# A change to a kernel

A Trainium2 kernel in Tile for eight cores. Each change is traced through the code before it is run; then its result is given, and at the end why.

## The inputs

From the reference program:

~~~python
kernel_name = 'mk_xattn_ffn_d1_seqx_r4_dd884b'
~~~

The reference program's inputs, by name, type and shape, before any split over the cores:

~~~text
x: bfloat16 [16, 100, 256]
ctx_1024: bfloat16 [16, 361, 256]
mask_Bx1x1xS2_ff1: bfloat16 [16, 1, 1, 361]
L0_xattn_wq: bfloat16 [256, 256]
L0_xattn_bq: bfloat16 [256]
L0_xattn_wk: bfloat16 [256, 256]
L0_xattn_bk: bfloat16 [256]
L0_xattn_wv: bfloat16 [256, 256]
L0_xattn_bv: bfloat16 [256]
L0_xattn_wo: bfloat16 [256, 256]
L0_xattn_bo: bfloat16 [256]
L0_ffn_norm_g: bfloat16 [256]
L0_ffn_norm_b: bfloat16 [256]
L0_ffn_slot_g: bfloat16 [256]
L0_ffn_slot_b: bfloat16 [256]
L0_ffn_scale: bfloat16 [1]
L0_ffn_slot_embeds: bfloat16 [16, 64, 256]
L0_ffn_Wg: bfloat16 [16, 256, 512]
L0_ffn_bg: bfloat16 [16, 512]
L0_ffn_Wu: bfloat16 [16, 256, 512]
L0_ffn_bu: bfloat16 [16, 512]
L0_ffn_Wd: bfloat16 [16, 512, 256]
L0_ffn_bd: bfloat16 [16, 256]
~~~

## The kernel

This version passes the check below. Lines that stand in the diff are not repeated here, as marked.

~~~python
from concourse import mybir, bass
from concourse.masks import make_identity
from concourse.libnrt import (
    PhysicalAddress,
    get_dma_mask_from_physical,
    logical_to_physical_core_id,
)
BF = mybir.dt.bfloat16
F32 = mybir.dt.float32
I32 = mybir.dt.int32
ACT = mybir.ActivationFunctionType
ALU = mybir.AluOpType
AX = mybir.AxisListType
ENG = mybir.EngineType
CORES = ("core_a", "core_b", "hbm")
def input_shard_spec():
    return {
# ... lines 18 to 29 stand in the diff
    x, ctx, mask = ins["x"], ins["ctx_1024"], ins["mask_Bx1x1xS2_ff1"]
# ... lines 31 to 112 stand in the diff
        xn2 = cp.tile([N, B, D], BF, name="xn2")
        xhT = cp.tile([128, B, 2, N], BF, name="xhT")
        Ebn = cp.tile([N, E, B, SL], BF, name="Ebn")
        rs_ = cp.tile([N, B, 2], F32, name="rs_")
# ... lines 117 to 129 stand in the diff
            nc.vector.tensor_scalar(out=vv[:P, :n], in0=mv[:P, :n, 1], scalar1=eps_a, scalar2=eps_b, op0=ALU.mult, op1=ALU.add)
            nc.gpsimd.tensor_tensor(out=rs[:P, :n], in0=vv[:P, :n], in1=nhalf[:P, :n], op=ALU.pow)
# ... lines 132 to 141 stand in the diff
            def logits(self, m):
                b, hf = self.b, self.hf
# ... lines 144 to 151 stand in the diff
                nc.tensor.matmul(self.lt, ident[:], self.nmx[:].rearrange("p (t o) -> p t o", o=1).broadcast_to([128, 4, N]),
                                 start=False, stop=True, skip_group_check=True)
                self.DT = rp.tile([128, 4, N], BF, name="DT", bufs=4)
                nc.scalar.activation(out=self.DT[:], in_=self.lt, func=ACT.Exp)
            def norm(self):
                cs = rp.tile([128, 4], F32, name="cs")
                cr = rp.tile([128, 4], F32, name="cr")
                nc.vector.tensor_reduce(out=cs[:], in_=self.DT[:], axis=AX.X, op=ALU.add)
                nc.vector.reciprocal(cr[:], cs[:])
                nc.vector.tensor_tensor(out=self.DT[:], in0=self.DT[:], in1=cr[:].rearrange("p (t o) -> p t o", o=1).broadcast_to([128, 4, N]), op=ALU.mult)
            def flip(self, m, eng):
                for t in range(4):
                    nc.tensor.transpose(m[:N, t * 128:(t + 1) * 128], self.DT[:, t, :], ident[:])
                self.Dn = rp.tile([N, 512], BF, name="Dn", bufs=4)
                eng(self.Dn[:], m[:N, 0:512])
            def slots(self, m, k, eng):
                b, hf = self.b, self.hf
                nc.tensor.matmul(m[:], xn2[:, b, k * 128:(k + 1) * 128], self.Dn[:], start=True, stop=True)
                dst = sT[:, k, hf * 8:hf * 8 + 8, b * SL:(b + 1) * SL]
                src = m[:].rearrange("p (e s) -> p e s", e=8)
                if eng is nc.scalar:
# ... lines 173 to 276 stand in the diff
                        nc.vector.tensor_tensor(out=dg[:], in0=ident[:N, 0:N].rearrange("p (o q) -> p o q", o=1).broadcast_to([N, 8, N]),
                                                in1=nm[:, gg * 8:gg * 8 + 8].rearrange("p (h o) -> p h o", o=1).broadcast_to([N, 8, N]), op=ALU.mult)
                        for t, (k0, kn) in enumerate(KT):
                            s = s_tile()
                            for r in range(2):
                                nc.tensor.matmul(s[:kn, r, 0:4 * N], KTt[64 * r:64 * r + 64, b, gg, k0:k0 + kn],
                                                 qbd[64 * r:64 * r + 64, gg, b, :, :], start=True, stop=False)
# ... lines 284 to 297 stand in the diff
                nc.vector.tensor_tensor(out=on[:, b, :].rearrange("p (h c) -> p h c", h=H), in0=ov[:, :, 0:HD],
                                        in1=rz[:].rearrange("p (h o) -> p h o", o=1).broadcast_to([N, H, HD]), op=ALU.mult)
            def wo(b):
                m = m_tile(BF)
                mo = m[:].rearrange("p (k c) -> p k c", k=2)
                for k in range(2):
                    nc.tensor.transpose(mo[:, k, 0:N], on[:, b, k * 128:(k + 1) * 128], ident[:N, :N])
                vcopy(ot[:, b, :, :], mo[:, :, 0:N])
                m = m_tile()
                for k in range(2):
                    nc.tensor.matmul(m[:N, 0:D], ot[:, b, k, :], w_sb["wo"][:, k, :], start=k == 0, stop=False)
                nc.tensor.matmul(m[:N, 0:D], ones_row[:, 0:N], rows[:, 3, :], start=False, stop=True)
                nc.vector.tensor_tensor(out=x1[:, b, :], in0=m[:N, 0:D], in1=x_sb[:, b, :], op=ALU.add)
            def ln2(b):
                mv, rs = ln_stats(x1[:, b:b + 1, :], 1, 1.0 + EPS, EPS * EPS, f"x1{b}")
                ln_apply(nc.vector, xn2[:, b, :], x1[:, b, :], mv, rs, 0, N)
                m = m_tile(BF)
# ... lines 315 to 404 stand in the diff
                pu = m_tile()
                for c in range(4):
                    for k in range(2):
                        nc.tensor.matmul(pg[:, c * 128:(c + 1) * 128], wg_sb[e][:, k, c * 128:(c + 1) * 128], sT[:, k, e, :], start=k == 0, stop=k == 1)
                for c in range(4):
                    for k in range(2):
                        nc.tensor.matmul(pu[:, c * 128:(c + 1) * 128], wu_sb[e][:, k, c * 128:(c + 1) * 128], sT[:, k, e, :], start=k == 0, stop=k == 1)
                ga[e] = rp.tile([128, 4, 128], BF, name="ga", bufs=3)
                hT[e] = rp.tile([128, 4, 128], BF, name="hT", bufs=3)
                for c in range(4):
                    nc.scalar.activation(out=ga[e][:, c, :], in_=pg[:, c * 128:(c + 1) * 128], func=ACT.Gelu, bias=bcol[:, e * 4 + c:e * 4 + c + 1])
                for c in range(4):
                    nc.vector.scalar_tensor_tensor(out=hT[e][:, c, :], in0=pu[:, c * 128:(c + 1) * 128], scalar=bcol[:, 64 + e * 4 + c:64 + e * 4 + c + 1],
                                                   in1=ga[e][:, c, :], op0=ALU.add, op1=ALU.mult)
            def down(e):
                po = m_tile()
                for c in range(4):
                    nc.tensor.matmul(po[:, 0:D], hT[e][:, c, :], wd_sb[e][:, c, :], start=c == 0, stop=c == 3)
                eo[e] = rp.tile([128, D], BF, name="eo", bufs=4)
                nc.vector.tensor_tensor(out=eo[e][:], in0=po[:, 0:D], in1=bd_bc[:, e, :], op=ALU.add)
# ... lines 425 to 453 stand in the diff
            nc.vector.reciprocal(ry[:], ry[:])
            for b in range(B):
                nc.vector.scalar_tensor_tensor(out=mine[:, b, :], in0=y[:N, b, 0:D], scalar=ry[:, b:b + 1], in1=x1[:, b, :], op0=ALU.mult, op1=ALU.add)
        ov = out[:, :, :].rearrange("(r b) n d -> n r b d", b=B)
        with tc.collective(replica_groups=[list(range(8))], shared_outs=[every[:]], sems=1) as cc:
            (recv,) = cc.sems
            for arm in tc.SwitchCoreId([ENG.Pool], n=256):
                rank = arm.logical % 8
                base = arm.logical - rank
                phys = [logical_to_physical_core_id(base + r, arm.node_id_4) for r in range(8)]
                masks = [get_dma_mask_from_physical(p, phys[0]) for p in phys]
                if rank:
                    pa = PhysicalAddress.from_phys(phys[0])
                    cc.remote_dma(every[:, rank, :], mine[:].rearrange("p b d -> p (b d)"), remote_sem=recv,
                                  pid=pa.pnc, routing_id=pa.rid, dma_engine_mask=masks[rank])
                else:
                    cc.wait_entry_barrier(synchronizes=[every[:]])
                    cc.wait_inc(recv, sum(bin(m).count("1") for m in masks[1:]), acquire=[every[:]])
        nc.sync.dma_start(out=ov[:, 0, :, :], in_=mine[:])
        nc.sync.dma_start(out=ov[:, 1:8, :, :], in_=every[:, 1:8, :].rearrange("p r (b d) -> p r b d", b=B))
~~~

## The check

Each version is built for the chip and then run in the instruction-level simulator with its race detector on. The run must end, and the outputs must be finite and agree with the reference within bounds. A version can fail by a data race, a semaphore race, a deadlock, NaN or inf, wrong values, a read of memory that it has not written, or a refusal by the build. The simulator fills memory that was never written with NaN and refuses most reads of bytes that still belong to an earlier tile. Tile gives a tile its slot at its first write; tiles of one tag take their slots in the order in which the code first writes them, while other ready work may be reordered; a deadlock over slots is found when the kernel is built.

## Change 1, to the kernel above

~~~diff
--- before.py
+++ after.py
@@ -18,12 +18,14 @@
         "x": (CORES, None, None),
         "ctx_1024": (CORES, None, None),
         "mask_Bx1x1xS2_ff1": (CORES, None, None, None),
+        "L0_ffn_slot_embeds": (CORES, None, None),
     }
 B, N, D, S2, H, HD = 2, 100, 256, 361, 16, 16
 E, SL, F = 16, 64, 512
 KT = [(0, 128), (128, 128), (256, 105)]
 EPS = 1e-5
 LIM = 280.0
+NW = 14
 def kernel(tc, ins, outs):
     nc = tc.nc
     out = outs[0]
@@ -31,82 +33,82 @@
     g = lambda n: ins["L0_" + n]
     with tc.sbuf_pool(name="cst", bufs=1) as cp, tc.sbuf_pool(name="rot", bufs=2) as rp:
         ident = cp.tile([128, 128], BF, name="ident")
-        make_identity(nc, ident[:])
+        with tc.high_priority():
+            make_identity(nc, ident[:])
+        ones = cp.tile([128, 128], BF, name="ones")
+        nc.vector.memset(ones[:], 1.0)
+        ones_row = ones[0:1, :]
+        nhalf = cp.tile([128, 2], F32, name="nhalf")
+        nc.vector.memset(nhalf[:], -0.5)
+        warm = cp.tile([1, 2], F32, name="warm")
+        mrow = cp.tile([1, B, 384], BF, name="mrow")
+        nc.vector.memset(mrow[:, :, S2:], 0.0)
         x_sb = cp.tile([N, B, D], BF, name="x_sb")
         ctx_sb = cp.tile([128, B, 3, D], BF, name="ctx_sb")
         w_sb = {nm: cp.tile([128, 2, D], BF, name=nm + "_sb") for nm in ("wk", "wq", "wv", "wo")}
+        se_sb = cp.tile([128, 1, D], BF, name="se_sb")
+        rows = cp.tile([1, 4, D], BF, name="rows")
+        vrow = cp.tile([8, 128], BF, name="vrow")
+        sc_row = cp.tile([1, 1], BF, name="sc_row")
+        brow = cp.tile([128, 128], BF, name="brow")
+        row = lambda nm: g(nm)[:].rearrange("(o d) -> o d", o=1)
         def ld_w(nm):
             nc.sync.dma_start(out=w_sb[nm][:], in_=g("xattn_" + nm)[:, :].rearrange("(k p) d -> p k d", p=128))
         def ld_ctx(b):
             nc.sync.dma_start(out=ctx_sb[:, b, 0:2, :], in_=ctx[b, 0:256, :].rearrange("(t p) d -> p t d", p=128))
-        def ld_ctx_tail(b):
-            nc.scalar.dma_start(out=ctx_sb[0:105, b, 2, :], in_=ctx[b, 256:361, :])
-        rows = cp.tile([1, 4, D], BF, name="rows")
-        mrow = cp.tile([B, S2], BF, name="mrow")
-        mbc = cp.tile([128, B, S2], BF, name="mbc")
-        row = lambda nm: g(nm)[:].rearrange("(o d) -> o d", o=1)
         nc.sync.dma_start(out=x_sb[:], in_=x[:, :, :].rearrange("b n d -> n b d"))
         ld_ctx(0)
-        ld_ctx_tail(0)
+        nc.scalar.dma_start(out=ctx_sb[0:105, 0, 2, :], in_=ctx[0, 256:361, :])
         ld_w("wk")
         nc.scalar.dma_start(out=rows[:, 0, :], in_=row("xattn_bk"))
+        ld_w("wq")
+        nc.scalar.dma_start(out=mrow[:, :, 0:S2], in_=mask[:, :, 0, :].rearrange("b o s -> o b s"))
         nc.scalar.dma_start(out=rows[:, 1, :], in_=row("xattn_bq"))
-        ld_w("wq")
-        nc.scalar.dma_start(out=mrow[:], in_=mask[:, 0, 0, :])
-        nc.scalar.dma_start(out=mbc[:], in_=mask[:, :, 0, :].rearrange("b o s -> o b s").broadcast_to([128, B, S2]))
+        nc.sync.dma_start(out=se_sb[:, 0, :], in_=g("ffn_slot_embeds")[:, :, :].rearrange("e s d -> (e s) d"))
         ld_w("wv")
-        nc.scalar.dma_start(out=rows[:, 2, :], in_=row("xattn_bv"))
         ld_ctx(1)
-        ld_ctx_tail(1)
+        nc.sync.dma_start(out=ctx_sb[0:105, 1, 2, :], in_=ctx[1, 256:361, :])
         ld_w("wo")
-        nc.scalar.dma_start(out=rows[:, 3, :], in_=row("xattn_bo"))
-        vrow = cp.tile([16, 128], BF, name="vrow")
-        for i, nm in enumerate(["ffn_norm_g", "ffn_norm_b", "ffn_slot_g", "ffn_slot_b"]):
+        for i, nm in enumerate(["ffn_slot_g", "ffn_slot_b", "ffn_norm_g", "ffn_norm_b"]):
             nc.gpsimd.dma_start(out=vrow[2 * i:2 * i + 2, :], in_=g(nm)[:].rearrange("(k p) -> k p", p=128))
-        sc_row = cp.tile([1, 1], BF, name="sc_row")
         nc.gpsimd.dma_start(out=sc_row[:], in_=g("ffn_scale")[:].rearrange("(o d) -> o d", o=1))
-        brow = cp.tile([128, 128], BF, name="brow")
+        nc.gpsimd.dma_start(out=rows[:, 2, :], in_=row("xattn_bv"))
+        nc.gpsimd.dma_start(out=rows[:, 3, :], in_=row("xattn_bo"))
         nc.gpsimd.dma_start(out=brow[0:64, :], in_=g("ffn_bg")[:, :].rearrange("e (c p) -> (e c) p", p=128))
         nc.gpsimd.dma_start(out=brow[64:128, :], in_=g("ffn_bu")[:, :].rearrange("e (c p) -> (e c) p", p=128))
-        se_sb = cp.tile([128, 8, D], BF, name="se_sb")
-        nc.sync.dma_start(out=se_sb[:], in_=g("ffn_slot_embeds")[:, :, :].rearrange("e s d -> (e s) d").rearrange("(t p) d -> p t d", p=128))
         bd_bc = cp.tile([128, E, D], BF, name="bd_bc")
         wg_sb, wu_sb, wd_sb = [], [], []
-        for e in range(E):
-            t1 = cp.tile([128, 2, F], BF, tag="wg", bufs=13, name="wg")
-            t2 = cp.tile([128, 2, F], BF, tag="wu", bufs=13, name="wu")
-            t3 = cp.tile([128, 4, D], BF, tag="wd", bufs=13, name="wd")
-            nc.sync.dma_start(out=t1[:], in_=g("ffn_Wg")[e].rearrange("(k p) f -> p k f", p=128))
-            nc.sync.dma_start(out=t2[:], in_=g("ffn_Wu")[e].rearrange("(k p) f -> p k f", p=128))
-            nc.sync.dma_start(out=t3[:], in_=g("ffn_Wd")[e].rearrange("(c p) o -> p c o", p=128))
-            wg_sb.append(t1); wu_sb.append(t2); wd_sb.append(t3)
-            if e in (1, 3, 5, 7):
-                q = 2 * (e - 1)
-                nc.sync.dma_start(out=bd_bc[:, q:q + 4, :], in_=g("ffn_bd")[q:q + 4, :].rearrange("(o e) d -> o e d", o=1).broadcast_to([128, 4, D]))
-        ones = cp.tile([128, 128], BF, name="ones")
-        nc.vector.memset(ones[:], 1.0)
-        ones_row = ones[0:1, :]
-        nhalf = cp.tile([128, 8], F32, name="nhalf")
-        nc.vector.memset(nhalf[:], -0.5)
+        def ld_experts():
+            for e in range(E):
+                t1 = cp.tile([128, 2, F], BF, tag="wg", bufs=NW, name="wg")
+                t2 = cp.tile([128, 2, F], BF, tag="wu", bufs=NW, name="wu")
+                t3 = cp.tile([128, 4, D], BF, tag="wd", bufs=NW, name="wd")
+                if e == 0:
+                    nc.vector.memset(t1[:, 0, 0:1], 0.0)
+                nc.sync.dma_start(out=t1[:], in_=g("ffn_Wg")[e].rearrange("(k p) f -> p k f", p=128))
+                nc.sync.dma_start(out=t2[:], in_=g("ffn_Wu")[e].rearrange("(k p) f -> p k f", p=128))
+                nc.sync.dma_start(out=t3[:], in_=g("ffn_Wd")[e].rearrange("(c p) o -> p c o", p=128))
+                wg_sb.append(t1); wu_sb.append(t2); wd_sb.append(t3)
+                if e in (1, 3, 5, 7):
+                    q = 2 * (e - 1)
+                    nc.sync.dma_start(out=bd_bc[:, q:q + 4, :], in_=g("ffn_bd")[q:q + 4, :].rearrange("(o e) d -> o e d", o=1).broadcast_to([128, 4, D]))
         hsel = cp.tile([128, 8], BF, name="hsel")
         hmask = cp.tile([128, 4], BF, name="hmask")
-        with nc.allow_low_precision("exact 0/1 sums"):
-            nc.vector.tensor_reduce(out=hsel[:], in_=ident[:].rearrange("p (j c) -> p j c", j=8), axis=AX.X, op=ALU.add)
-            nc.vector.tensor_tensor(out=hmask[:], in0=hsel[:, 0:4], in1=hsel[:, 4:8], op=ALU.add)
         xn = cp.tile([N, B, D], BF, name="xn")
         x1 = cp.tile([N, B, D], F32, name="x1")
         xnT = cp.tile([128, 2, B * N], BF, name="xnT")
         vcol = cp.tile([128, 8], F32, name="vcol")
         bcol = cp.tile([128, 128], F32, name="bcol")
-        mb = cp.tile([128, 3, B], F32, name="mb")
+        mb = cp.tile([128, B, 3], F32, name="mb")
         mbs = cp.tile([128, B, 3], F32, name="mbs")
-        maxm = cp.tile([128, B], F32, name="maxm")
+        maxm = cp.tile([1, B], F32, name="maxm")
         ctxT = cp.tile([128, B, 2, S2], BF, name="ctxT")
         KTt = cp.tile([128, B, 2, S2], BF, name="KTt")
         qbd = cp.tile([128, 2, B, 4, N], BF, name="qbd")
         vaug = cp.tile([128, B, 3, H, HD + 1], BF, name="vaug")
         nc.gpsimd.memset(vaug[:, :, :, :, HD:HD + 1], 1.0)
-        seT = cp.tile([128, 2, E * SL], BF, name="seT")
+        se1 = cp.tile([128, 2, 128], BF, name="se1")
+        seT = cp.tile([128, 8, 2, 128], BF, name="seT")
         PT = [cp.tile([128, 3, H * N], BF, name=f"pt{b}") for b in range(B)]
         on = cp.tile([N, B, D], BF, name="on")
         ot = cp.tile([128, B, 2, N], BF, name="ot")
@@ -117,13 +119,12 @@
         ET = cp.tile([128, E, N], BF, name="ET")
         sT = cp.tile([128, 2, E, 128], BF, name="sT")
         every = cp.tile([N, 8, B * D], BF, name="every")
-        nc.gpsimd.memset(every[:], 0.0)
         def ln_stats(src, n, eps_a, eps_b, tag):
             P = src.shape[0]
-            st = rp.tile([128, 8, 6], F32, name="st_" + tag)
-            mv = rp.tile([128, 8, 2], F32, name="mv_" + tag)
-            vv = rp.tile([128, 8], F32, name="vv_" + tag)
-            rs = rp.tile([128, 8], F32, name="rs_" + tag)
+            st = rp.tile([128, 2, 6], F32, name="st_" + tag, bufs=1)
+            mv = rp.tile([128, 2, 2], F32, name="mv_" + tag, bufs=1)
+            vv = rp.tile([128, 2], F32, name="vv_" + tag, bufs=1)
+            rs = rp.tile([128, 2], F32, name="rs_" + tag, bufs=1)
             for i in range(n):
                 nc.vector.bn_stats(out=st[:P, i, :], in_=src[:, i, :])
                 nc.vector.bn_aggr(out=mv[:P, i, :], in_=st[:P, i, :])
@@ -132,10 +133,10 @@
             return mv, rs
         def ln_apply(eng, dst, src, mv, rs, i, P):
             eng.tensor_scalar(out=dst, in0=src, scalar1=mv[:P, i, 0:1], scalar2=rs[:P, i:i + 1], op0=ALU.subtract, op1=ALU.mult)
-        ng = lambda k: vcol[:, 0 + k:1 + k]
-        nb = lambda k: vcol[:, 2 + k:3 + k]
-        sg = lambda k: vcol[:, 4 + k:5 + k]
-        sb_ = lambda k: vcol[:, 6 + k:7 + k]
+        sg = lambda k: vcol[:, 0 + k:1 + k]
+        sb_ = lambda k: vcol[:, 2 + k:3 + k]
+        ng = lambda k: vcol[:, 4 + k:5 + k]
+        nb = lambda k: vcol[:, 6 + k:7 + k]
         class Gate:
             def __init__(self, b, hf):
                 self.b, self.hf = b, hf
@@ -144,8 +145,7 @@
                 self.lt = lt = m[:, 0:4 * N].rearrange("p (t n) -> p t n", t=4)
                 for t in range(4):
                     for k in range(2):
-                        c = (hf * 4 + t) * 128
-                        nc.tensor.matmul(lt[:, t, :], seT[:, k, c:c + 128], xhT[:, b, k, :], start=t == 0 and k == 0, stop=True, skip_group_check=True)
+                        nc.tensor.matmul(lt[:, t, :], seT[:, hf * 4 + t, k, :], xhT[:, b, k, :], start=t == 0 and k == 0, stop=True, skip_group_check=True)
                 self.nmx = rp.tile([128, 4], BF, name="nmx")
                 nc.vector.tensor_reduce(out=self.nmx[:], in_=lt, axis=AX.X, op=ALU.max, negate=True)
             def shift(self):
@@ -173,104 +173,107 @@
                     nc.scalar.activation(out=dst, in_=src, func=ACT.Identity, bias=nb(k), scale=ng(k))
                 else:
                     nc.vector.tensor_scalar(out=dst, in0=src, scalar1=ng(k), scalar2=nb(k), op0=ALU.mult, op1=ALU.add)
-        def combine_exp(b, m_tile):
-            rm = rp.tile([N, 2], F32, name="rm")
-            ms = []
-            for hf in range(2):
-                m = m_tile()
-                for k in range(2):
-                    nc.tensor.matmul(m[:N, :], xhT[:, b, k, :], seT[:, k, hf * 512:(hf + 1) * 512], start=k == 0, stop=k == 1)
-                nc.vector.tensor_reduce(out=rm[:, hf:hf + 1], in_=m[:N, :], axis=AX.X, op=ALU.max)
-                ms.append(m)
-            rmm = rp.tile([N, 1], F32, name="rmm")
-            nc.vector.tensor_reduce(out=rmm[:], in_=rm[:], axis=AX.X, op=ALU.max, negate=True)
-            for hf in range(2):
-                nc.scalar.activation(out=Ebn[:, hf * 8:hf * 8 + 8, b, :], in_=ms[hf][:N, :].rearrange("p (e s) -> p e s", e=8), func=ACT.Exp,
-                                     bias=rmm[:], accum_out=rs_[:, b, hf:hf + 1])
+        class Combine:
+            def __init__(self, b):
+                self.b = b
+                self.rm = rp.tile([N, 2], F32, name="rm")
+                self.rmm = rp.tile([N, 1], F32, name="rmm")
+                self.ms = [None, None]
+            def logits(self, hf, m):
+                self.ms[hf] = m
+                for k in range(2):
+                    nc.tensor.matmul(m[:N, :], xhT[:, self.b, k, :], seT[:, hf * 4:hf * 4 + 4, k, :], start=k == 0, stop=k == 1)
+            def top(self, hf):
+                nc.vector.tensor_reduce(out=self.rm[:, hf:hf + 1], in_=self.ms[hf][:N, :], axis=AX.X, op=ALU.max)
+                if hf == 1:
+                    nc.vector.tensor_reduce(out=self.rmm[:], in_=self.rm[:], axis=AX.X, op=ALU.max, negate=True)
+            def exp(self, hf):
+                nc.scalar.activation(out=Ebn[:, hf * 8:hf * 8 + 8, self.b, :], in_=self.ms[hf][:N, :].rearrange("p (e s) -> p e s", e=8), func=ACT.Exp,
+                                     bias=self.rmm[:], accum_out=rs_[:, self.b, hf:hf + 1])
         vcopy = lambda o, i: nc.vector.tensor_copy(o, i)
         acopy = lambda o, i: nc.scalar.copy(o, i)
+        ctx_ms = tc.manual_schedule(engines={ENG.PE, ENG.Activation, ENG.DVE})
+        ctx_ms.__enter__()
         with tc.psum_pool(name="psA", bufs=1) as pp:
             def m_tile(dt=F32):
                 return pp.tile([128, 512] if dt == F32 else [128, 1024], dt, tag="m", bufs=4, name="m")
             def s_tile():
                 return pp.tile([128, 2, 512], F32, tag="s", bufs=2, name="s")
-            def ctx_transpose(b):
+            def ctx_transpose(b, cpy):
                 m = m_tile(BF)
                 mvw = m[:].rearrange("p (k c) -> p k c", k=2)
                 for k in range(2):
                     for t, (k0, kn) in enumerate(KT):
                         nc.tensor.transpose(mvw[:, k, k0:k0 + kn], ctx_sb[:kn, b, t, k * 128:(k + 1) * 128], ident[:kn, :kn])
-                acopy(ctxT[:, b, 0, :], mvw[:, 0, 0:S2])
-                vcopy(ctxT[:, b, 1, :], mvw[:, 1, 0:S2])
-            def k_proj(b):
+                    cpy[k](ctxT[:, b, k, :], mvw[:, k, 0:S2])
+            qmx = cp.tile([128, 2, B], F32, name="qmx")
+            kmx = cp.tile([128, 2, B], F32, name="kmx")
+            flag = [cp.tile([1, 1], I32, name=f"flag{b}") for b in range(B)]
+            def k_mm(b):
+                ms = [m_tile(), m_tile()]
+                for k in range(2):
+                    for gg in range(2):
+                        nc.tensor.matmul(ms[gg][:, 0:S2], w_sb["wk"][:, k, gg * 128:(gg + 1) * 128], ctxT[:, b, k, :], start=k == 0, stop=False)
                 for gg in range(2):
-                    m = m_tile()
-                    for k in range(2):
-                        nc.tensor.matmul(m[:, 0:S2], w_sb["wk"][:, k, gg * 128:(gg + 1) * 128], ctxT[:, b, k, :], start=k == 0, stop=False)
-                    nc.tensor.matmul(m[:, 0:S2], rows[:, 0, gg * 128:(gg + 1) * 128], ones_row[:, 0:1].broadcast_to([1, S2]), start=False, stop=True)
-                    (acopy if gg == 0 else vcopy)(KTt[:, b, gg, :], m[:, 0:S2])
-            qmx = cp.tile([128, 2, B], F32, name="qmx")
-            def q_proj():
-                for gg in range(2):
-                    m = m_tile()
-                    for k in range(2):
-                        nc.tensor.matmul(m[:, 0:B * N], w_sb["wq"][:, k, gg * 128:(gg + 1) * 128], xnT[:, k, :], start=k == 0, stop=False)
-                    nc.tensor.matmul(m[:, 0:B * N], rows[:, 1, gg * 128:(gg + 1) * 128], ones_row[:, 0:1].broadcast_to([1, B * N]), start=False, stop=True)
-                    mq = m[:, 0:B * N].rearrange("p (b q) -> p b q", b=B)
-                    nc.vector.tensor_reduce(out=qmx[:, gg, :], in_=mq, axis=AX.X, op=ALU.max, apply_absolute_value=True)
-                    for b in range(B):
-                        nc.vector.tensor_tensor(
-                            out=qbd[:, gg, b, :, :],
-                            in0=m[:, b * N:(b + 1) * N].rearrange("p (o q) -> p o q", o=1).broadcast_to([128, 4, N]),
-                            in1=hmask[:].rearrange("p (j o) -> p j o", o=1).broadcast_to([128, 4, N]), op=ALU.mult)
-            flag = [None] * B
+                    nc.tensor.matmul(ms[gg][:, 0:S2], rows[:, 0, gg * 128:(gg + 1) * 128], ones_row[:, 0:1].broadcast_to([1, S2]), start=False, stop=True)
+                return ms
+            def k_out(b, ms, gg, cpy):
+                nc.vector.tensor_reduce(out=kmx[:, gg, b:b + 1], in_=ms[gg][:, 0:S2], axis=AX.X, op=ALU.max, apply_absolute_value=True)
+                cpy(KTt[:, b, gg, :], ms[gg][:, 0:S2])
+            def q_mm(gg):
+                m = m_tile()
+                for k in range(2):
+                    nc.tensor.matmul(m[:, 0:B * N], w_sb["wq"][:, k, gg * 128:(gg + 1) * 128], xnT[:, k, :], start=k == 0, stop=False)
+                nc.tensor.matmul(m[:, 0:B * N], rows[:, 1, gg * 128:(gg + 1) * 128], ones_row[:, 0:1].broadcast_to([1, B * N]), start=False, stop=True)
+                return m
+            def q_max(m, gg):
+                nc.vector.tensor_reduce(out=qmx[:, gg, :], in_=m[:, 0:B * N].rearrange("p (b q) -> p b q", b=B), axis=AX.X, op=ALU.max, apply_absolute_value=True)
+            def q_out(m, gg, b):
+                nc.vector.tensor_tensor(
+                    out=qbd[:, gg, b, :, :],
+                    in0=m[:, b * N:(b + 1) * N].rearrange("p (o q) -> p o q", o=1).broadcast_to([128, 4, N]),
+                    in1=hmask[:].rearrange("p (j o) -> p j o", o=1).broadcast_to([128, 4, N]), op=ALU.mult)
             def guard(b):
-                kmx = rp.tile([128, 2], F32, name="kmx")
-                nc.vector.tensor_reduce(out=kmx[:], in_=KTt[:, b, :, :], axis=AX.X, op=ALU.max, apply_absolute_value=True)
                 pr = rp.tile([128, 2, 8], BF, name="pr")
                 for gg in range(2):
-                    nc.vector.tensor_scalar(out=pr[:, gg, :], in0=hsel[:], scalar1=kmx[:, gg:gg + 1], scalar2=qmx[:, gg, b:b + 1], op0=ALU.mult, op1=ALU.mult)
+                    nc.vector.tensor_scalar(out=pr[:, gg, :], in0=hsel[:], scalar1=kmx[:, gg, b:b + 1], scalar2=qmx[:, gg, b:b + 1], op0=ALU.mult, op1=ALU.mult)
                 m = m_tile()
                 nc.tensor.matmul(m[:, 0:16], ones[:], pr[:].rearrange("p g h -> p (g h)"), start=True, stop=True)
                 bd = rp.tile([128, 1], F32, name="bd")
                 nc.vector.tensor_reduce(out=bd[:], in_=m[:, 0:16], axis=AX.X, op=ALU.max)
                 fl = rp.tile([128, 1], F32, name="fl")
-                nc.vector.tensor_scalar(out=fl[:], in0=bd[:], scalar1=LIM, scalar2=None, op0=ALU.is_gt)
-                nc.vector.scalar_tensor_tensor(out=mbs[:, b, :], in0=fl[:].broadcast_to([128, 3]), scalar=-1e30, in1=mb[:, :, b], op0=ALU.mult, op1=ALU.add)
-                flag[b] = cp.tile([1, 1], I32, name=f"flag{b}")
-                nc.vector.tensor_copy(flag[b][:], fl[0:1, :])
-            def v_proj(b):
-                for t, (k0, kn) in enumerate(KT):
-                    m = m_tile()
-                    for k in range(2):
-                        nc.tensor.matmul(m[:kn, 0:D], ctxT[:, b, k, k0:k0 + kn], w_sb["wv"][:, k, :], start=k == 0, stop=False)
-                    nc.tensor.matmul(m[:kn, 0:D], ones_row[:, 0:kn], rows[:, 2, :], start=False, stop=True)
-                    vcopy(vaug[:kn, b, t, :, 0:HD], m[:kn, 0:D].rearrange("p (h c) -> p h c", h=H))
-            def scores(b):
-                pt = PT[b]
-                for gg in range(2):
-                    for t, (k0, kn) in enumerate(KT):
-                        s = s_tile()
-                        for r in range(2):
-                            nc.tensor.matmul(s[:kn, r, 0:4 * N], KTt[64 * r:64 * r + 64, b, gg, k0:k0 + kn],
-                                             qbd[64 * r:64 * r + 64, gg, b, :, :], start=True, stop=True)
-                        nc.scalar.activation(
-                            out=pt[:kn, t, gg * 8 * N:(gg + 1) * 8 * N].rearrange("p (r c) -> p r c", r=2),
-                            in_=s[:kn, :, 0:4 * N], func=ACT.Exp, bias=mbs[:kn, b, t:t + 1], scale=0.25)
+                nc.vector.tensor_scalar(out=fl[:], in0=bd[:], scalar1=LIM, scalar2=-1e30, op0=ALU.is_gt, op1=ALU.mult)
+                nc.vector.tensor_scalar(out=mbs[:, b, :], in0=mb[:, b, :], scalar1=fl[:], scalar2=None, op0=ALU.add)
+                nc.vector.tensor_scalar(out=flag[b][:], in0=bd[0:1, :], scalar1=LIM, scalar2=None, op0=ALU.is_gt)
+            def v_proj(b, t):
+                k0, kn = KT[t]
+                m = m_tile()
+                for k in range(2):
+                    nc.tensor.matmul(m[:kn, 0:D], ctxT[:, b, k, k0:k0 + kn], w_sb["wv"][:, k, :], start=k == 0, stop=False)
+                nc.tensor.matmul(m[:kn, 0:D], ones_row[:, 0:kn], rows[:, 2, :], start=False, stop=True)
+                vcopy(vaug[:kn, b, t, :, 0:HD], m[:kn, 0:D].rearrange("p (h c) -> p h c", h=H))
+            def score(b, i):
+                gg, t = i // 3, i % 3
+                k0, kn = KT[t]
+                s = s_tile()
+                for r in range(2):
+                    nc.tensor.matmul(s[:kn, r, 0:4 * N], KTt[64 * r:64 * r + 64, b, gg, k0:k0 + kn],
+                                     qbd[64 * r:64 * r + 64, gg, b, :, :], start=True, stop=True)
+                nc.scalar.activation(
+                    out=PT[b][:kn, t, gg * 8 * N:(gg + 1) * 8 * N].rearrange("p (r c) -> p r c", r=2),
+                    in_=s[:kn, :, 0:4 * N], func=ACT.Exp, bias=mbs[:kn, b, t:t + 1], scale=0.25)
             def fallback(b):
                 pt = PT[b]
                 fv = nc.values_load(flag[b][0:1, 0:1], engines=[ENG.PE, ENG.Activation, ENG.DVE], skip_runtime_bounds_check_because="only compared with zero")
                 with tc.If(fv != 0):
-                    nm = rp.tile([N, H], BF, name="nm")
-                    mfb = rp.tile([1, S2], BF, name="mfb", bufs=1)
-                    nc.vector.tensor_scalar(out=mfb[:], in0=mbc[0:1, b, :], scalar1=maxm[0:1, b:b + 1], scalar2=4e9, op0=ALU.subtract, op1=ALU.mult)
+                    nm = rp.tile([N, H], BF, name="nm", bufs=1)
                     for h2 in range(H // 2):
                         s = s_tile()
                         for i in range(2):
                             h = 2 * h2 + i
                             gg, r, j = h // 8, (h // 4) % 2, h % 4
                             nc.tensor.matmul(s[:N, i, 0:S2], qbd[64 * r:64 * r + 64, gg, b, j, :], KTt[64 * r:64 * r + 64, b, gg, :], start=True, stop=False)
-                            nc.tensor.matmul(s[:N, i, 0:S2], ones_row[:, 0:N], mfb[:], start=False, stop=True)
+                            nc.tensor.matmul(s[:N, i, 0:S2], ones_row[:, 0:N], mrow[:, b, 0:S2], start=False, stop=True)
                         nc.vector.tensor_reduce(out=nm[:, 2 * h2:2 * h2 + 2], in_=s[:N, :, 0:S2], axis=AX.X, op=ALU.max, negate=True)
                     for gg in range(2):
                         dg = rp.tile([N, 8, N], BF, name="dg", bufs=1)
@@ -284,14 +287,14 @@
                                 nc.tensor.matmul(s[:kn, r, 0:4 * N], ones[:N, 0:kn], dg[:, 4 * r:4 * r + 4, :], start=False, stop=True)
                             nc.scalar.activation(
                                 out=pt[:kn, t, gg * 8 * N:(gg + 1) * 8 * N].rearrange("p (r c) -> p r c", r=2),
-                                in_=s[:kn, :, 0:4 * N], func=ACT.Exp, bias=mb[:kn, t, b:b + 1], scale=0.25)
-            def av(b):
-                o = m_tile()
+                                in_=s[:kn, :, 0:4 * N], func=ACT.Exp, bias=mb[:kn, b, t:t + 1], scale=0.25)
+            def av(b, o, hs):
                 pt = PT[b]
-                for h in range(H):
+                for h in hs:
                     w = N if h % 8 == 7 else 128
                     for t, (k0, kn) in enumerate(KT):
                         nc.tensor.matmul(o[:w, h * 17:(h + 1) * 17], pt[:kn, t, h * N:h * N + w], vaug[:kn, b, t, h, :], start=t == 0, stop=t == 2)
+            def av_out(b, o):
                 ov = o[:N, 0:H * 17].rearrange("p (h c) -> p h c", h=H)
                 rz = rp.tile([N, H], F32, name="rz")
                 nc.vector.reciprocal(rz[:], ov[:, :, 16])
@@ -315,90 +318,131 @@
                 mx = m[:].rearrange("p (k c) -> p k c", k=2)
                 for k in range(2):
                     nc.tensor.transpose(mx[:, k, 0:N], xn2[:, b, k * 128:(k + 1) * 128], ident[:N, :N])
-                nc.scalar.activation(out=xhT[:, b, 0, :], in_=mx[:, 0, 0:N], func=ACT.Identity, bias=nb(0), scale=ng(0))
-                nc.vector.tensor_scalar(out=xhT[:, b, 1, :], in0=mx[:, 1, 0:N], scalar1=ng(1), scalar2=nb(1), op0=ALU.mult, op1=ALU.add)
+                for k in range(2):
+                    nc.vector.tensor_scalar(out=xhT[:, b, k, :], in0=mx[:, k, 0:N], scalar1=ng(k), scalar2=nb(k), op0=ALU.mult, op1=ALU.add)
+            nc.scalar.activation(out=warm[:], in_=nhalf[0:1, 0:2], func=ACT.Exp)
+            with nc.allow_low_precision("exact 0/1 sums"):
+                nc.vector.tensor_reduce(out=hsel[:], in_=ident[:].rearrange("p (j c) -> p j c", j=8), axis=AX.X, op=ALU.add)
+                nc.vector.tensor_tensor(out=hmask[:], in0=hsel[:, 0:4], in1=hsel[:, 4:8], op=ALU.add)
             mv, rs = ln_stats(x_sb, B, 1.0, EPS, "x")
+            ctx_transpose(0, [acopy, acopy])
+            nc.vector.tensor_reduce(out=maxm[:], in_=mrow[:, :, 0:S2], axis=AX.X, op=ALU.max)
             for b in range(B):
                 ln_apply(nc.vector, xn[:, b, :], x_sb[:, b, :], mv, rs, b, N)
-            ctx_transpose(0)
-            k_proj(0)
             m = m_tile(BF)
             mq = m[:].rearrange("p (k c) -> p k c", k=2)
             for b in range(B):
                 for k in range(2):
                     nc.tensor.transpose(mq[:, k, b * N:(b + 1) * N], xn[:, b, k * 128:(k + 1) * 128], ident[:N, :N])
             vcopy(xnT[:], mq[:, :, 0:B * N])
-            nc.vector.tensor_reduce(out=maxm[:], in_=mbc[:], axis=AX.X, op=ALU.max)
-            m = m_tile(BF)
-            mm_ = m[:, 0:6].rearrange("p (t b) -> p t b", t=3)
-            for t, (k0, kn) in enumerate(KT):
-                nc.tensor.transpose(mm_[:kn, t, :], mrow[0:B, k0:k0 + kn], ident[:B, :B])
-                for b in range(B):
-                    nc.vector.tensor_scalar(out=mb[:kn, t, b:b + 1], in0=mm_[:kn, t, b:b + 1], scalar1=maxm[:kn, b:b + 1], scalar2=1e9, op0=ALU.subtract, op1=ALU.mult)
-            nc.gpsimd.memset(mb[96:128, 2, :], 0.0)
-            q_proj()
+            ks0 = k_mm(0)
+            for b in range(B):
+                nc.vector.tensor_scalar(out=mrow[:, b, 0:S2], in0=mrow[:, b, 0:S2], scalar1=maxm[:, b:b + 1], scalar2=4e9, op0=ALU.subtract, op1=ALU.mult)
+            for gg in range(2):
+                k_out(0, ks0, gg, acopy)
+            qs = [q_mm(0)]
+            q_max(qs[0], 0)
+            q_out(qs[0], 0, 0)
+            qs.append(q_mm(1))
+            q_max(qs[1], 1)
+            m = m_tile()
+            for b in range(B):
+                for t in range(3):
+                    nc.tensor.matmul(m[:, b * 3 + t:b * 3 + t + 1], mrow[:, b, t * 128:(t + 1) * 128], ones_row[:, 0:1], start=True, stop=True)
+            nc.vector.tensor_scalar(out=mb[:].rearrange("p b t -> p (b t)"), in0=m[:, 0:6], scalar1=0.25, scalar2=None, op0=ALU.mult)
             guard(0)
-            scores(0)
-            v_proj(0)
-            ctx_transpose(1)
-            k_proj(1)
-            guard(1)
-            fallback(0)
-            av(0)
-            scores(1)
-            v_proj(1)
-            wo(0)
+            score(0, 0)
+            score(0, 1)
+            q_out(qs[1], 1, 0)
+            mv, rs = ln_stats(se_sb, 1, 1.0, EPS, "se")
             m = m_tile(BF)
             nc.tensor.transpose(m[:, 0:8], vrow[0:8, :], ident[:8, :8])
             vcopy(vcol[:], m[:, 0:8])
-            scl = rp.tile([128, 1], F32, name="scl")
             m = m_tile()
             nc.tensor.matmul(m[:, 0:1], ones_row, sc_row[:], start=True, stop=True)
+            scl = rp.tile([128, 1], F32, name="scl", bufs=1)
             vcopy(scl[:], m[:, 0:1])
-            nc.vector.tensor_scalar(out=vcol[:, 4:8], in0=vcol[:, 4:8], scalar1=scl[:], scalar2=None, op0=ALU.mult)
+            nc.vector.tensor_scalar(out=vcol[:, 0:4], in0=vcol[:, 0:4], scalar1=scl[:], scalar2=None, op0=ALU.mult)
+            sen = rp.tile([128, D], BF, name="sen", bufs=1)
+            ln_apply(nc.vector, sen[:], se_sb[:, 0, :], mv, rs, 0, 128)
+            m = m_tile(BF)
+            for k in range(2):
+                nc.tensor.transpose(m[:, k * 128:(k + 1) * 128], sen[:, k * 128:(k + 1) * 128], ident[:])
+            for k in range(2):
+                nc.vector.tensor_scalar(out=se1[:, k, :], in0=m[:, k * 128:(k + 1) * 128], scalar1=sg(k), scalar2=sb_(k), op0=ALU.mult, op1=ALU.add)
+            with tc.collective(replica_groups=[list(range(8))], shared_outs=[seT[:]], sems=1) as cc:
+                (recv,) = cc.sems
+                cc.remote_dma_broadcast_einops(seT[:].rearrange("p r k c -> p r (k c)"), se1[:].rearrange("p k c -> p (k c)"), remote_sem=recv, repeat="R p f -> S p R f")
+                cc.wait_inc(recv, 16, acquire=[seT[:]])
+            nc.gpsimd.memset(every[:], 0.0)
+            score(0, 2)
+            ld_experts()
+            v_proj(0, 0)
+            score(0, 3)
+            v_proj(0, 1)
+            score(0, 4)
+            v_proj(0, 2)
+            score(0, 5)
+            ctx_transpose(1, [vcopy, vcopy])
+            for gg in range(2):
+                q_out(qs[gg], gg, 1)
+            ks1 = k_mm(1)
+            for gg in range(2):
+                k_out(1, ks1, gg, vcopy)
+            guard(1)
+            fallback(0)
+            score(1, 0)
+            score(1, 1)
+            o = m_tile()
+            av(0, o, range(0, 8))
+            score(1, 2)
+            av(0, o, range(8, 16))
+            av_out(0, o)
+            score(1, 3)
+            v_proj(1, 0)
+            wo(0)
+            score(1, 4)
+            v_proj(1, 1)
+            v_proj(1, 2)
             m = m_tile(BF)
             nc.tensor.transpose(m[:, 0:128], brow[:], ident[:])
             vcopy(bcol[:], m[:, 0:128])
-            sen = cp.tile([128, 8, D], BF, name="sen")
-            mv, rs = ln_stats(se_sb, 8, 1.0, EPS, "se")
-            for t in range(8):
-                ln_apply(nc.gpsimd, sen[:, t, :], se_sb[:, t, :], mv, rs, t, 128)
-            for half in range(2):
-                m = m_tile(BF)
-                ms = m[:].rearrange("p (k c) -> p k c", k=2)
-                for t in range(4):
-                    for k in range(2):
-                        nc.tensor.transpose(ms[:, k, t * 128:(t + 1) * 128], sen[:, half * 4 + t, k * 128:(k + 1) * 128], ident[:])
-                for k in range(2):
-                    nc.vector.tensor_scalar(out=seT[:, k, half * 512:(half + 1) * 512], in0=ms[:, k, :], scalar1=sg(k), scalar2=sb_(k), op0=ALU.mult, op1=ALU.add)
+            ln2(0)
+            score(1, 5)
             G = [[Gate(b, hf) for hf in range(2)] for b in range(B)]
-            ln2(0)
-            for hf in range(2):
-                G[0][hf].logits(m_tile())
-                G[0][hf].shift()
-                G[0][hf].norm()
-                G[0][hf].flip(m_tile(BF), vcopy)
-                for k in range(2):
-                    G[0][hf].slots(m_tile(), k, nc.vector)
+            C = [Combine(b) for b in range(B)]
             fallback(1)
-            av(1)
+            G[0][0].logits(m_tile())
+            o = m_tile()
+            av(1, o, range(0, 16))
+            av_out(1, o)
+            G[0][0].shift()
+            G[0][1].logits(m_tile())
             wo(1)
-            combine_exp(0, m_tile)
+            G[0][1].shift()
+            G[0][0].norm()
             ln2(1)
         with tc.psum_pool(name="psB", bufs=1, reuse_waits="tile") as pp:
             def m_tile(dt=F32):
                 return pp.tile([128, 512] if dt == F32 else [128, 1024], dt, tag="m", bufs=6, name="m2")
             y = pp.tile([128, 2, 512], F32, tag="y", bufs=1, name="y")
+            G[0][0].flip(m_tile(BF), acopy)
             G[1][0].logits(m_tile())
             G[1][0].shift()
+            G[0][0].slots(m_tile(), 0, nc.scalar)
+            G[0][0].slots(m_tile(), 1, nc.scalar)
             G[1][0].norm()
             G[1][1].logits(m_tile())
             G[1][1].shift()
             G[1][0].flip(m_tile(BF), acopy)
             G[1][0].slots(m_tile(), 0, nc.scalar)
             G[1][0].slots(m_tile(), 1, nc.vector)
-            combine_exp(1, m_tile)
-            G[1][1].norm()
+            for b in range(B):
+                for hf in range(2):
+                    C[b].logits(hf, m_tile())
+                    C[b].top(hf)
+                for hf in range(2):
+                    C[b].exp(hf)
             ga, hT, eo = {}, {}, {}
             def gate_up(e):
                 pg = m_tile()
@@ -425,29 +469,40 @@
             def combine(e):
                 for b in range(B):
                     nc.tensor.matmul(y[:N, b, 0:D], ET[64 * b:64 * b + 64, e, :], eo[e][64 * b:64 * b + 64, :], start=e == 0, stop=e == E - 1)
-            with tc.manual_schedule(engines={ENG.PE}):
-                for i in range(E + 1):
-                    if i < E:
-                        gate_up(i)
-                    if i == 1:
-                        G[1][1].flip(m_tile(BF), vcopy)
-                    if i == 2:
-                        for hf in range(2):
-                            m = m_tile(BF)
-                            for j in range(8):
-                                e = hf * 8 + j
-                                nc.tensor.transpose(m[:, j * N:(j + 1) * N], Ebn[:, e, :, :].rearrange("p b s -> p (b s)"), ident[:N, :N])
-                            (acopy if hf else vcopy)(ET[:, hf * 8:hf * 8 + 8, :], m[:, 0:8 * N].rearrange("p (e n) -> p e n", e=8))
-                    if i >= 1:
-                        down(i - 1)
-                    if i == 3:
-                        G[1][1].slots(m_tile(), 0, nc.vector)
-                        G[1][1].slots(m_tile(), 1, nc.scalar)
-                    if i >= 3 and i % 2 == 1:
-                        combine(i - 3)
-                        combine(i - 2)
-                combine(E - 2)
-                combine(E - 1)
+            def et_flip(hf):
+                m = m_tile(BF)
+                for j in range(8):
+                    nc.tensor.transpose(m[:, j * N:(j + 1) * N], Ebn[:, hf * 8 + j, :, :].rearrange("p b s -> p (b s)"), ident[:N, :N])
+                (vcopy if hf else acopy)(ET[:, hf * 8:hf * 8 + 8, :], m[:, 0:8 * N].rearrange("p (e n) -> p e n", e=8))
+            for i in range(E + 1):
+                if i < E:
+                    gate_up(i)
+                if i == 2:
+                    et_flip(0)
+                if i >= 1:
+                    down(i - 1)
+                if i == 1:
+                    G[0][1].norm()
+                if i == 2:
+                    G[0][1].flip(m_tile(BF), vcopy)
+                if i == 3:
+                    G[0][1].slots(m_tile(), 0, nc.vector)
+                    G[0][1].slots(m_tile(), 1, nc.scalar)
+                if i == 4:
+                    G[1][1].norm()
+                if i == 5:
+                    G[1][1].flip(m_tile(BF), acopy)
+                if i == 6:
+                    G[1][1].slots(m_tile(), 0, nc.vector)
+                    G[1][1].slots(m_tile(), 1, nc.scalar)
+                if i == 8:
+                    et_flip(1)
+                if i >= 3 and i % 2 == 1:
+                    combine(i - 3)
+                    combine(i - 2)
+            combine(E - 2)
+            combine(E - 1)
+            ctx_ms.__exit__(None, None, None)
             mine = cp.tile([N, B, D], BF, name="mine")
             ry = cp.tile([N, B], F32, name="ry")
             nc.vector.tensor_reduce(out=ry[:], in_=rs_[:], axis=AX.X, op=ALU.add)
~~~

### Trace

1. Hunks in order.
 a. `input_shard_spec` shards `L0_ffn_slot_embeds` on axis 0 over the cores; `NW = 14`.
 b. Setup: `mrow` becomes `[1, B, 384]`, `se_sb` `[128, 1, D]`; `mbc` goes; vrow order swaps; loads change queue; expert loads move into `ld_experts`; `mb` becomes `[128, B, 3]`; `se1` is new; `seT` becomes `[128, 8, 2, 128]`.
 c. `every` memset moves; `ln_stats` tiles shrink to 2 rows and bufs=1; vcol indices swap.
 d. `Gate.logits` indexes the new `seT`; `combine_exp` becomes class `Combine`.
 e. psA helpers are split; `manual_schedule` covers PE, Activation and DVE; `mb` comes from matmuls; a collective fills `seT`.
 f. psB: gates, `et_flip` and combine are reordered; `ctx_ms` exits after `combine(E - 1)`.

2. Shard shape. E=16 over 8 cores gives 2 experts of 64 slots, 128 rows. `"e s d -> (e s) d"` gives [128, 256], the shape of `se_sb[:, 0, :]`. Core r holds rows 128r to 128r+127, experts 2r and 2r+1. This fits.

3. Vector order. The enumerate writes slot_g to rows 0:2, slot_b 2:4, norm_g 4:6, norm_b 6:8. `sg` reads 0+k, `sb_` 2+k, `ng` 4+k, `nb` 6+k, and the scale is applied to `vcol[:, 0:4]`. All agree. `vcol` is written before `se1`, which precedes ln2.

4. Mask. Columns 361 to 383 get the memset, 0 to 360 the DMA. `maxm` is reduced on partition 0, then `mrow` becomes (mask-max)*4e9 in place, with output and input exactly aligned. The b,t matmul has lhsT [1,128] and rhs [1,1], so column b*3+t receives `mrow[b, t*128+p]` for all 128 partitions, t=2 reaching 383 exactly. Does start=True in one bank spoil neighbours? The Trainium skill's PSUM page says it clears bits, not data, and each column here is a complete one-matmul group. Scaling by 0.25 restores 1e9. Every partition of `mb` is written, so removing the memset of `mb[96:128]` leaves no hole. The fallback's `mrow[:, b, 0:S2]` carries the same 4e9 form as the removed `mfb`.

5. Guard. `kmx` is now reduced from PSUM before the copy, per gg and b, both written before `guard(b)`. `fl` is 0 or -1e30; `mbs = mb + fl`; `flag` is 0 or 1 from `bd[0:1, :]`. The scalar operands are [128,1] F32. Values agree with the old form.

6. qbd order. `score(0, 0..2)` uses gg=0, written by `q_out(qs[0], 0, 0)`; `score(0, 3)` uses gg=1, written by `q_out(qs[1], 1, 0)` after `score(0, 1)`. For b=1 both run before `score(1, 0)`. `av(0, ...)` follows six scores and three v_proj calls; for b=1, `score(1, 5)` and `v_proj(1, 2)` precede `av(1, ...)`.

7. Slots of tag m in psA, bufs=4. Does a fixed order make a fifth tile wait on a later reader?
 - ctx_transpose(0) takes one and releases it, xnT takes one, ks0 two; k_out closes those.
 - qs[0] and qs[1] stay live until `q_out(qs[gg], gg, 1)`. Between lie mb, guard, vcol, scl, sen, three v_proj and ctx_transpose(1), each one tile consumed before the next. The peak is 3.
 - ks1 takes 2 after the q tiles close; guard(1) takes 1.
 - o(0) is live across score(1,2) only. At the end, G00's logits and o(1), then G01's logits, then wo(1): at most 2 or 3.
 No cycle. Tag s, bufs=2: each tile is read by ACT right after its matmuls. Banks are 4 + 2*2 = 8.

8. psB: 6 m banks plus 2 for y is 8. Combine holds 2, gate_up 2, and the others one. `lt` of G[0][1] is consumed by `shift` inside psA; only DT crosses. DT has bufs=4 for four gates, so no DT waits for another's slot.

9. Expert loop. Experts 0 to 7 read `sT` hf=0, written by G00 and G10 before the loop. Experts 8 to 15 need hf=1: G01 slots at i=3, G11 slots at i=6, gate_up(8) at i=8. ET half 0 is flipped at i=2, first combine(0) at i=3; half 1 is flipped at i=8, combine(8) comes at i=11. At i=15 combine(12) and (13), afterwards 14 and 15. eo: before combine at i=5, tiles 2, 3, 4 are live, under 4. Closed.

10. Weights. E=16 against 14 slots: e=14 waits for gate_up(0) and down(0). Is anything those need queued later on sync? After `ld_experts` sync carries only the final stores, and bd_bc's last piece (q=12) is issued at e=7. No cycle. The `memset(t1[:, 0, 0:1])` is a write before the DMA over the same tile, which Tile orders.

11. Space. NW adds 3 * 2048 = 6144 bytes. Removed: se_sb 3584, sen 4096 to 512 (3584), mbc 1444, mfb 722, and about 1900 in ln_stats. Added: se1 512 and about 800 for mrow. The net is a fall of over 3 KiB.

12. New matmul operands. `seT[:, hf*4:hf*4+4, k, :]` is [128, 4, 128], 512 columns, into one bank `m[:N, :]`; the expert order e = 2r + half matches `(e s)`. Kept code pairs a 2-D output with a 3-D moving operand in the score matmuls, so the form is accepted by that call. `ctx_transpose` now copies half k=0 while k=1 transposes are next in the same bank; Tile serializes two engines on one bank within a tensor, so no collision.

13. Collective. `se1` is written by DVE in both k before `remote_dma_broadcast_einops`. The output is `p r (k c)` = [128, 8, 256], input [128, 256]; rank R lands at index R for every destination S. Nothing but the broadcast writes `seT`, and it is the only tile of its name in `cst`, so no earlier tile holds it. Could a fast peer write before readiness? `shared_outs=[seT[:]]` declares it, as the last collective does for `every`, where senders likewise call no entry barrier. Could the reads run early? Every read follows `wait_inc(recv, 16, acquire=[seT[:]])`. Is 16 the full count? Two engines for each of eight senders would give 16; the builder call's engine split is not printed, and the Trainium skill does not say. No printed line contradicts it.

14. Pool order. The se rsqrt precedes se1, the send and the wait; ln2's pow may sit behind the wait, but that send does not depend on ln2. `every` is memset before the last collective, whose readiness covers it. No cross-core cycle is seen: each core's send waits for the peers' readiness, and its data depends only on its own loads, DVE and PE work ahead of the collective.

15. Weighing. No fault was found in slots, indices, initialization or space. The riskiest access is the PE read of `seT` after the broadcast, closed by `cc.wait_inc(recv, 16, acquire=[seT[:]])`; the remaining doubt is the count 16. The forecast is a pass.

Verdict before the run: it passes the check (chance of passing: 80 in 100).

### Result

The version passed the check.

## Why change 1 passed

A near version read memory that it had not written, or went out of bounds:

~~~text
concourse.bass_interp.WorkerFailure: Worker process crashed during simulation: 3 (exit code 1), 6 (exit code 1)
Worker 3 raised RuntimeError: Attempt to read data for sbuf tensor every_173 (id: 49) accessed memory that's uninitialized
(The other workers' errors are in this exception's `raised`, and on stderr.)
~~~

From that version to this one:

~~~diff
--- before.py
+++ after.py
@@ -120,5 +120,4 @@
         sT = cp.tile([128, 2, E, 128], BF, name="sT")
         every = cp.tile([N, 8, B * D], BF, name="every")
-        nc.gpsimd.memset(every[0:1, 0:1, 0:1], 0.0)
         def ln_stats(src, n, eps_a, eps_b, tag):
             P = src.shape[0]
@@ -376,4 +375,5 @@
                 cc.remote_dma_broadcast_einops(seT[:].rearrange("p r k c -> p r (k c)"), se1[:].rearrange("p k c -> p (k c)"), remote_sem=recv, repeat="R p f -> S p R f")
                 cc.wait_inc(recv, 16, acquire=[seT[:]])
+            nc.gpsimd.memset(every[:], 0.0)
             score(0, 2)
             ld_experts()
~~~

The easiest place to break was the filling of `every`. The last store, `in_=every[:, 1:8, :]`, stands outside the rank arms, so every core reads those seven slices locally. A core with nonzero rank only sends: `cc.remote_dma(every[:, rank, :], ...)` targets `phys[0]`, and no peer writes that core's `every`. Only rank 0 receives all seven slices. On the others the bytes come from `nc.gpsimd.memset(every[:], 0.0)` alone, and change 1 moves that line without narrowing it.

The near version set one element, `every[0:1, 0:1, 0:1]`, which lies in slice 0, outside the slices read. Worker 3 reported `every_173` uninitialized, and worker 6 crashed too; the reader is not named, but that store is the only line that reads `every`. Two workers of nonzero rank fit.

The full memset stands before the last collective in program order. On rank 0, `shared_outs=[every[:]]` covers the buffer, so peers' data lands after the zeros, and `acquire=[every[:]]` makes the store wait for the count. The kernel before change 1 held the same full memset beside the allocation. The rule, no read of unwritten bytes, comes from the check and the message; what a chip would store from such bytes was not run.

The trace in hindsight. The forecast was right. Step 14 came nearest, placing the memset of `every` before the last collective, but no step asked who fills `every[:, 1:8, :]` on nonzero ranks; step 15 put the risk on `seT`.

Step 7, "each tile is read by ACT right after its matmuls": in `fallback` the `nm` loop's `s` tiles are read by `nc.vector.tensor_reduce`.



Step 14, "pow may sit behind the wait": `cc.wait_inc`, as called here, holds no engine. The same step's "depends only on its own loads, DVE and PE work" leaves out Pool: `se1` needs the `nc.gpsimd.tensor_tensor` pow in `ln_stats`.

Step 13's guess of two per sender is settled: each of eight senders adds 2, giving 16. Step 12 accepted the operand form from kept code; the pass settles that for the build.

To carry over. When a buffer is filled remotely on one rank but read outside the rank arms on all, check that a local write covers every slice read on the ranks that receive nothing, and that this write comes before the collective that shares the buffer.
